# A change to a kernel

A Trainium2 kernel in raw Bass. Each change is traced through the code before it is run; then its result is given, and at the end why.

## The inputs

From the reference program:

~~~python
kernel_name = 'mk_decoder_postln_d2_seqx_r8_f0df78'
~~~

The reference program's inputs, by name, type and shape:

~~~text
x: float32 [8, 128, 512]
ctx_4096: float32 [8, 128, 512]
L0_attn_W_in: float32 [2048, 512]
L0_attn_conv_w: float32 [1024, 4]
L0_attn_conv_b: float32 [1024]
L0_attn_W_x: float32 [64, 1024]
L0_attn_W_dt: float32 [1024, 32]
L0_attn_b_dt: float32 [1024]
L0_attn_A_log: float32 [1024, 16]
L0_attn_D: float32 [1024]
L0_attn_W_out: float32 [512, 1024]
L0_ffn_qweight: int32 [512, 512]
L0_ffn_scales: float32 [512, 8]
L0_ffn_zeros: float32 [512, 8]
L0_ffn_lora_A: float32 [16, 512]
L0_ffn_lora_B: float32 [512, 16]
L0_ffn_bias: float32 [512]
L1_attn_Win: float32 [64, 512]
L1_attn_bin: float32 [64]
L1_attn_ln1_w: float32 [4, 64]
L1_attn_ln1_b: float32 [4, 64]
L1_attn_phz_re: float32 [4, 64]
L1_attn_phz_im: float32 [4, 64]
L1_attn_lc_re: float32 [4, 64]
L1_attn_lc_im: float32 [4, 64]
L1_attn_sc_lin: float32 [4, 64]
L1_attn_ln2_w: float32 [4, 64]
L1_attn_ln2_b: float32 [4, 64]
L1_attn_W1: float32 [4, 256, 64]
L1_attn_b1: float32 [4, 256]
L1_attn_W2: float32 [4, 64, 256]
L1_attn_b2: float32 [4, 64]
L1_attn_lnl_w: float32 [64]
L1_attn_lnl_b: float32 [64]
L1_attn_Wout: float32 [512, 64]
L1_attn_bout: float32 [512]
L1_xattn_Wq: float32 [512, 4096]
L1_xattn_bq: float32 [4096]
L1_xattn_Wkv: float32 [512, 2048]
L1_xattn_bkv: float32 [2048]
L1_xattn_Wo: float32 [4096, 512]
L1_xattn_bo: float32 [512]
L1_ffn_route_w: float32 [8, 512]
L1_ffn_A: float32 [8, 16, 512]
L1_ffn_Bw: float32 [8, 512, 16]
~~~

## The kernel

This version passes the check below. Parts that the changes do not touch are left out, as marked.

~~~python
from contextlib import ExitStack
import numpy as np
import concourse.bass as bass
from concourse import mybir
F32 = mybir.dt.float32
F32R = mybir.dt.float32r
I32 = mybir.dt.int32
U32 = mybir.dt.uint32
ALU = mybir.AluOpType
ACT = mybir.ActivationFunctionType
AX = mybir.AxisListType
P = 128
B = 8
L = 128
D = 512
KD = D // P
HB = B // 2
HT = HB * L
DI = 1024
MD = DI // P
# ... lines 21 to 26 stand in the diff
DEPTH, DIM, DFF = 4, 64, 256
XP_AT, BACK_AT, TR_AT, DT_AT = 10, 11, 13, 14
ROUTED_FROM = 40
EARLY = 2
KVL = 8
KV_EMPTY = (1 + 1 * KVL + 5, 1 + 2 * KVL + 5)
NKV, GQ = 8, 4
# ... lines 34 to 36 left out
_COLS = [("convw", MD * CV), ("convb", MD), ("bdt", MD), ("alog", MD * NS), ("dskip", MD),
         ("bq", NKV * GQ), ("bk", NKV), ("bv", NKV), ("ln1w", DEPTH), ("ln1b", DEPTH),
         ("ln2w", DEPTH), ("ln2b", DEPTH), ("lnlw", 1), ("lnlb", 1), ("b1", DEPTH * 2),
         ("pre", DEPTH), ("pim", DEPTH), ("lre", DEPTH), ("lim", DEPTH), ("ident", P),
# ... lines 41 to 55 left out
def fourier():
# ... lines 57 to 85 left out
    ii = cos.copy()
    ii[0] = np.cos(np.pi * t[0]) / (2 * L)
    m["o_rr"], m["o_ii"] = cos, ii
    m["o_ri"], m["o_ir"] = -sin * (fc > 0), sin * (fc > 0)
# ... lines 90 to 96 stand in the diff
        names = {}
        def sem(name):
            names[name] = ctx.enter_context(nc.semaphore(name))
            return names[name]
# ... lines 101 to 109 left out
        sb("arena_space", [P, 172 * KB])
        def part(at, size, parts=P):
            return arena[0:parts, int(at * KB):int(at * KB) + size]
        x_tok = sb("x_tok", [P, B, D])
        prm = sb("prm", [P, NPAR])
        row = sb("row", [P, NROW])
        amat = sb("amat", [P, MD * NS])
        lnst = sb("lnst", [P, B, 6])
        lnmv = sb("lnmv", [P, B, 2])
        lnve = sb("lnve", [P, B])
        lnrs = sb("lnrs", [P, B])
        halfneg = sb("halfneg", [P, 16])
        def pc(name):
            a, b = COL[name]
            return prm[:, a:b]
# ... lines 125 to 127 left out
        ident = pc("ident")
        psum = ctx.enter_context(nc.psum_tensor("psum", [P, 8 * 512], F32))
        bank = [psum[:, i * 512:(i + 1) * 512] for i in range(8)]
# ... lines 131 to 134 left out
        wqs = w_split[:, 0:12 * KB].rearrange("p (i s n) -> p i s n", i=2, s=3)
        wos = w_split[:, 12 * KB:44 * KB].rearrange("p (i s n) -> p i s n", i=2, s=8)
        xTh = part(0, KD * HT).rearrange("p (k n) -> p k n", k=KD)
        wring = part(8, 4 * 512).rearrange("p (s n) -> p s n", s=4)
# ... lines 139 to 156 stand in the diff
        dt = part(128, MD * HT).rearrange("p (m t) -> p m t", m=MD)
        g = part(144, MD * HT).rearrange("p (m t) -> p m t", m=MD)
# ... lines 159 to 165 stand in the diff
        fm = {k: four_sb[:, i, :] for i, k in enumerate(FOUR)}
        qf = part(22, D)
        m12 = part(24, 2 * D).rearrange("p (i n) -> p i n", i=2)
        negmax = part(28, KD)
# ... lines 170 to 184 left out
        qw_sb = sb("qw_sb", [P, 1, D], I32)
        lora = part(104, 2 * D, 16).rearrange("p (i n) -> p i n", i=2)
        x2T = part(112, KD * B * L).rearrange("p (k n) -> p k n", k=KD)
        rtab = part(128, DEPTH * HT).rearrange("p (l t) -> p l t", l=DEPTH)
# ... lines 189 to 191 left out
        tsm = sb("tsm", [P, 12, DEPTH])
# ... lines 193 to 195 left out
        dys = part(152, 2 * HT).rearrange("p (h t) -> p h t", h=2)
        dz = part(156, 2 * HT).rearrange("p (h t) -> p h t", h=2)
        df = part(160, 2 * 2 * HT).rearrange("p (h k t) -> p h k t", h=2, k=2)
# ... lines 199 to 201 left out
        dwout_sb = sb("dwout_sb", [DIM, D])[:, :]
        dsc = part(109, DEPTH * DIM).rearrange("p (l o) -> p l o", l=DEPTH)
        dst = sb("dst", [P, B, 6])
        dmv = sb("dmv", [P, B, 2])
        dve_ = sb("dve_", [P, B])
        drs = sb("drs", [P, B])
# ... lines 208 to 211 left out
        qT = part(80, 2 * GQ * HT).rearrange("p (s j n) -> p s j n", s=2, j=GQ)
# ... lines 213 to 217 left out
        amax = sb("amax", [P, 4])
        asum = sb("asum", [P, 2, 4])
        ainv = sb("ainv", [P, 4])
# ... lines 221 to 224 left out
        ri8 = sb("ri8", [P, 8], U32)
        rif = part(38.5, 8)
        rwt = part(38.75, 8)
        wh = part(39, P)
        whT = part(40, P)
# ... lines 230 to 236 stand in the diff
            "pad_zero", "zero_done", "amat_done", "deq_done",
# ... lines 238 to 244 stand in the diff
            "vf_done", "vri_sb", "wT_done", "wT_sb", "wf_done", "m4_done", "xat_done",
            "lora_done", "weff_done", "xTt", "xT_sb", "xbias", "ffn_done",
            "tab_a", "tab_b", "tab_c", "tab_d", "tab_e", "tab_done",
            "h0_done", "h0_read", "d_ve", "d_rs", "d_yn", "d_tr", "d_ys", "d_z", "d_conv", "d_hread", "d_yT",
# ... lines 249 to 253 left out
        S = type("S", (), ls)
        block = ctx.enter_context(nc.Block())
        def lnc(stage, b):
            if stage == 4 and b >= HB:
                return stage * B + HB + b + 1
# ... lines 259 to 264 stand in the diff
                return [(at // 4, at % 4, 2)]
            at = s - (2 * NKV * HB + 1)
            return [(HB + at - k, k, ((at % 2), 2, 3, 4 + at - k)[k]) for k in (3, 2, 1, 0) if 0 <= at - k < HB]
        SLOTS = 2 * NKV * HB + 8
        @block.sync
        def _(sp):
            def load(dst, src, s):
                sp.dma_start(dst, src).then_inc(s, 16)
            load(prm[:, :], par, S.par_in)
            for h in range(2):
                if h:
                    sp.wait_ge(S.y_done, MD)
                for k in range(KD):
                    load(xTh[:, k, :], xT[h, :, k, :], (S.xT_in0, S.xT_in1, S.xT_in2, S.xT_in3)[k])
                    if k == 0:
                        load(wring[:, 0, :], win[0], S.w_in0)
                for m in range(1, 16):
                    i = h * 16 + m
                    if m >= 4:
                        sp.wait_ge(S.wi_lo, i - 3)
                    load(wring[:, i % 4, :], win[m], (S.w_in0, S.w_in1, S.w_in2, S.w_in3)[i % 4])
                    if i == 5:
                        load(wx_sb, wx, S.wx_in)
                        load(wdt_sb, wdt, S.wx_in)
                        load(row[:, :], rows.partition_broadcast(P), S.row_in)
# ... lines 290 to 307 stand in the diff
            load(ctx_sb, ctxtok, S.ctxtok_in)
            load(four_sb, four, S.four_in)
            for i, t in enumerate((sc, ze)):
                for half in range(2):
                    load(sz[64 * half:64 * half + 64, i, :, :], t[half].partition_broadcast(64), S.sz_in)
            load(lora[:, 0, :], loraA, S.lora_in)
            load(lora[:, 1, :], loraBT, S.lora_in)
            load(ctxT_sb, ctxT, S.ctxT_in)
            for k in range(KD):
                if k:
                    sp.wait_ge(S.deq_done, k)
                load(qw_sb[:, 0, :], qw[k], S.qw_in)
            sp.wait_ge(S.weff_done, KD)
            load(dw2_sb, dw2, S.dwt_in)
            load(dwin_sb, dwin, S.dwt_in)
            load(dwout_sb, dwout, S.dwt_in)
            load(dw1_sb, dw1, S.dwt_in)
            load(wv_sb, wv, S.wv_in)
            for i in range(NKV):
                if i >= 2:
                    sp.wait_ge(S.kv_ps, 2 * (i - 1))
                load(wk_sb[:, i % 2, :], wk[i], (S.wk_in0, S.wk_in1)[i % 2])
            sp.wait_ge(S.d_conv, 2 * DEPTH)
            NT = 2 * NKV * GQ
            AHEAD = 6
            for i in range(NT + AHEAD):
                if i < NT:
                    if i >= 2:
                        sp.wait_ge(S.wq_lo, i - 1)
                    load(wq_sb[:, i % 2, :], wq[i // GQ % NKV, :, (i % GQ) * 512:(i % GQ + 1) * 512],
                         (S.wq_in0, S.wq_in1)[i % 2])
                o = i - AHEAD
                if o >= 0:
                    if o >= 3:
                        sp.wait_ge(S.wo_lo, o - 2)
                    if o == ROUTED_FROM - 5:
                        sp.wait_ge(S.av_ps, NKV * HB)
                        load(ra_sb, ra, S.ra_in)
                        load(bw_sb, bwT, S.ra_in)
                    load(wo_sb[:, o % 3, :], wo[o // GQ % NKV, :, o % GQ, :], (S.wo_in0, S.wo_in1, S.wo_in2)[o % 3])
            for b in range(B):
                sp.wait_ge(S.x_done, lnc(5, b))
                sp.dma_start(out[b], x_tok[:, b, :]).then_inc(S.stored, 16)
            sp.wait_ge(S.stored, 16 * B)
        @block.tensor
        def _(pe):
            mm = nc.tensor.matmul
            def mm3(o, l, r, start, stop):
                mm(o, l[0], r[0], start=start, stop=False)
                mm(o, l[0], r[1], start=False, stop=False)
                return mm(o, l[1], r[0], start=False, stop=stop)
            def in_proj(h, m):
                i = h * 16 + m
                pe.wait_ge(S.wi_lo, i + 1)
# ... lines 362 to 370 left out
                last.then_inc(S.inproj, 1)
            for h in range(2):
# ... lines 373 to 376 left out
                for k in range(MD):
                    last = mm(bank[3][0:SSM, :], wx_sb[:, k, :], u[:, k, :], start=(k == 0), stop=(k == MD - 1))
# ... lines 379 to 382 left out
                for b in range(HB):
                    last = nc.tensor.transpose(bank[2][:, b * SSM:(b + 1) * SSM], ssmc[:, b * L:(b + 1) * L],
                                               ident[0:SSM, 0:SSM])
# ... lines 386 to 389 left out
                for b in range(HB):
                    last = nc.tensor.transpose(bank[3][0:SSM, b * L:(b + 1) * L], ssmn[:, b, :], ident)
# ... lines 392 to 395 left out
                for m in range(MD):
                    i = h * MD + m
                    if m >= 4:
                        pe.wait_ge(S.dt_relu, i - 3)
                    last = mm(bank[4 + m % 4][:, :], wdt_sb[:, m * P:(m + 1) * P], ssmT[0:RK, :],
                              start=True, stop=True)
                    last.then_inc(S.dt_proj, 1)
# ... lines 403 to 420 stand in the diff
                    if b >= 2:
                        pe.wait_ge(S.x_sum, lnc(0, h * HB + b - 2))
                    for k in range(MD):
                        last = mm(bank[b % 2][:, :], g[:, k, b * L:(b + 1) * L], wout_sb[:, k, :],
                                  start=(k == 0), stop=(k == MD - 1))
                    last.then_inc(S.wout_done, 1)
            def spectra(b):
                if b == 0:
# ... lines 429 to 431 left out
                    pe.wait_ge(S.y_done, 2 * MD)
                if b >= 1:
                    pe.wait_ge(S.m12_done, b)
                mm(bank[1][:, :], fm["q"], ctx_sb[:, b, :], start=True, stop=True)
                mm(bank[2][:, :], fm["k_swap"], ctx_sb[:, b, :], start=True, stop=True).then_inc(S.kf_done, 1)
                pe.wait_ge(S.x_done, lnc(0, b))
                mm(bank[0][:, :], fm["q"], x_tok[:, b, :], start=True, stop=True).then_inc(S.qf_done, 1)
            def correlate(b):
# ... lines 440 to 442 left out
                for t in range(KD):
                    o = bank[3][:, t * P:(t + 1) * P]
                    mm(o, m12[:, 0, t * P:(t + 1) * P], fm["c_re"], start=True, stop=False)
                    last = mm(o, m12[:, 1, t * P:(t + 1) * P], fm["c_im"], start=False, stop=True)
                last.then_inc(S.corr, 1)
            def weights(b):
                if b >= 1:
                    pe.wait_ge(S.m4_done, b)
                mm(bank[5][:, :], fm["v_re"], ctx_sb[:, b, :], start=True, stop=True)
                mm(bank[6][:, :], fm["v_im"], ctx_sb[:, b, :], start=True, stop=True).then_inc(S.vf_done, 1)
                pe.wait_ge(S.wn_done, b + 1)
                for t in range(KD):
                    last = nc.tensor.transpose(bank[4][:, t * P:(t + 1) * P], wn[:, b % 2, t * P:(t + 1) * P], ident)
# ... lines 456 to 458 left out
                mm(bank[5][:, :], fm["w_re"], wT, start=True, stop=True)
                mm(bank[6][:, :], fm["w_im"], wT, start=True, stop=True).then_inc(S.wf_done, 1)
            def aggregate(b):
# ... lines 462 to 464 left out
                for i, k in enumerate(("o_rr", "o_ri", "o_ir", "o_ii")):
                    last = mm(bank[7][:, :], fm[k], m4[:, i, :], start=(i == 0), stop=(i == 3))
# ... lines 467 to 469 left out
            for b in range(B):
# ... lines 471 to 475 left out
                else:
# ... lines 477 to 480 left out
                    for k in range(KD):
                        mm(bank[1 + k][:, :], lora[:, 0, k * P:(k + 1) * P], lora[:, 1, :],
                           start=True, stop=True).then_inc(S.lora_done, 1)
                aggregate(b)
            def turn(stage, b, n, bk):
# ... lines 486 to 488 left out
                for k in range(KD):
                    last = nc.tensor.transpose(bank[bk][:, k * P:(k + 1) * P], x_tok[:, b, k * P:(k + 1) * P], ident)
# ... lines 491 to 493 left out
            for b in range(B):
# ... lines 495 to 499 left out
                for k in range(KD):
                    last = mm(bank[2 + b % 2][:, :], x2T[:, k, b * L:(b + 1) * L], weff[:, k, :],
# ... lines 502 to 615 left out
            def routed(b, step, bk):
# ... lines 617 to 633 left out
                elif step == 2:
                    pe.wait_ge(S.r_wh, b + 1)
                    nc.tensor.transpose(bank[bk][:, 0:P], wh, ident).then_inc(S.wh_ps, 1)
                else:
                    pe.wait_ge(S.whT_done, b + 1)
                    mm(bank[bk][:, :], whT, bw_sb, start=True, stop=True).then_inc(S.rf_ps, 1)
# ... lines 640 to 700 left out
        def _(act):
            def av(o, i, f, **k):
                return nc.scalar.activation(o, i, f, **k)
# ... lines 704 to 709 left out
            av(amat[:, :], pc("alog"), ACT.Exp).then_inc(S.amat_done, 1)
            def split_in(i):
# ... lines 712 to 714 left out
                if i >= 3:
                    act.wait_ge(S.inproj, i - 2)
                av(win_s[:, 0, i % 3, :], wring[:, i % 4, :], ACT.Identity).then_inc(S.wi_hi, 1)
            for h in range(2):
                def silu_u(m):
                    act.wait_ge(S.conv_done, h * MD + m + 1)
                    av(u[:, m, :], conv[:, m % 2, :], ACT.Silu).then_inc(S.u_done, 1)
                if h:
                    act.wait_ge(S.y_done, MD)
                for k in range(KD):
# ... lines 725 to 727 left out
                    av(xin[:, 0, k, :], xTh[:, k, :], ACT.Identity).then_inc(S.xs_hi, 1)
                split_in(h * 16 + 1)
                def in_out(m):
                    if m + 2 < 16:
                        split_in(h * 16 + m + 2)
                    act.wait_ge(S.inproj, h * 16 + m + 1)
                    if m < MD:
                        if m >= 2:
                            act.wait_ge(S.conv_done, h * MD + m - 1)
                        av(xpad[:, m % 2, :, CV - 1:], bank[m % 2][:, :].rearrange("p (b t) -> p b t", b=HB),
                           ACT.Identity).then_inc(S.in_evac, 1)
                        if m >= 1:
                            silu_u(m - 1)
                    else:
                        if m == MD:
                            silu_u(MD - 1)
                        av(g[:, m - MD, :], bank[m % 2][:, :], ACT.Silu).then_inc(S.in_evac, 1)
# ... lines 745 to 747 left out
                av(ssmc, bank[3][0:SSM, :], ACT.Identity).then_inc(S.xp_sb, 1)
# ... lines 749 to 751 left out
                av(ssmsq, bank[2][:, 0:HB * SSM], ACT.Square).then_inc(S.ssm_sq, 1)
# ... lines 753 to 755 left out
                av(ssmT[:, :], bank[3][0:SSM, :], ACT.Identity).then_inc(S.ssmT_sb, 1)
                for m in range(TR_AT, DT_AT):
                    in_out(m)
                def exp_dt(m):
                    act.wait_ge(S.dt_abs, h * MD + m + 1)
                    av(dt[:, m, :], dt[:, m, :], ACT.Exp, scale=-1.0).then_inc(S.dt_exp, 1)
                def ln_dt(m):
                    act.wait_ge(S.dt_w, h * MD + m + 1)
                    av(sp_w[:, m, :], sp_w[:, m, :], ACT.Ln).then_inc(S.dt_ln, 1)
                for m in range(MD):
                    act.wait_ge(S.dt_proj, h * MD + m + 1)
                    av(dt[:, m, :], bank[4 + m % 4][:, :], ACT.Abs, bias=pc("bdt")[:, m:m + 1]).then_inc(S.dt_abs, 1)
                for m in range(EARLY):
                    exp_dt(m)
                for m in range(EARLY):
                    ln_dt(m)
                for m in range(DT_AT, 16):
                    in_out(m)
# ... lines 774 to 802 stand in the diff
            def spectra(b):
                act.wait_ge(S.qf_done, b + 1)
                if b >= 1:
                    act.wait_ge(S.m12_done, b)
                av(qf, bank[0][:, :], ACT.Identity).then_inc(S.qf_sb, 1)
            def weights(b):
                act.wait_ge(S.rep_done, b + 1)
                for t in range(KD):
                    last = av(ee[:, t * P:(t + 1) * P], bank[3][:, t * P:(t + 1) * P], ACT.Exp, bias=negmax[:, t:t + 1])
                last.then_inc(S.ee_done, 1)
            def products(b):
# ... lines 814 to 816 left out
                av(vri[:, 0, :], bank[5][:, :], ACT.Identity)
                av(vri[:, 1, :], bank[6][:, :], ACT.Identity).then_inc(S.vri_sb, 1)
                act.wait_ge(S.wT_done, b + 1)
                av(wT, bank[4][:, :], ACT.Identity).then_inc(S.wT_sb, 1)
# ... lines 821 to 828 left out
            def turned(b, n, bk):
                act.wait_ge(S.xTt, n + 1)
                av(x2T[:, :, b * L:(b + 1) * L], bank[bk][:, :].rearrange("p (k t) -> p k t", k=KD),
                   ACT.Identity).then_inc(S.xT_sb, 1)
# ... lines 833 to 836 left out
            def keys_values(at):
                if at in KV_EMPTY:
                    return
                n = at - sum(at > e for e in KV_EMPTY)
                act.wait_ge(S.kv_ps, n + 1)
                o = bank[3 + 4 * (n % 2)][:, :]
                if n < 2 * NKV:
                    av(KT[:, n // 2, (n % 2) * HT:(n % 2 + 1) * HT], o, ACT.Identity,
                       bias=pc("bk")[:, n // 2:n // 2 + 1]).then_inc(S.kv_sb, 1)
                else:
                    b, c = (n - 2 * NKV) // 2, n % 2
                    av(V[:, b, c * 512:(c + 1) * 512], o, ACT.Identity).then_inc(S.kv_sb, 1)
            def split_q(n):
                if n < 2 * NKV * GQ:
# ... lines 851 to 853 left out
                    av(wqs[:, 0, n % 3, :], wq_sb[:, n % 2, :], ACT.Identity).then_inc(S.wq_hi, 1)
            keys_values(0)
            for l in range(DEPTH + 1):
# ... lines 857 to 861 left out
                if l < DEPTH:
                    for h in range(2):
                        act.wait_ge(S.d_tr, 4 * l + h + 1)
                        av(dys[:, h, :], bank[4 * h][:, :], ACT.Silu, scale=pc("ln1w")[:, l:l + 1],
                           bias=pc("ln1b")[:, l:l + 1]).then_inc(S.d_ys, 1)
# ... lines 867 to 869 left out
                wn_, bn_ = (pc("ln2w")[0:DIM, l:l + 1], pc("ln2b")[0:DIM, l:l + 1]) if l < DEPTH else \
                    (pc("lnlw")[0:DIM, :], pc("lnlb")[0:DIM, :])
                for h in range(2):
                    act.wait_ge(S.d_tr, 4 * l + (2 if l < DEPTH else 0) + h + 1)
                    av(dys[0:DIM, h, :], bank[4 * h][0:DIM, :], ACT.Identity, scale=wn_, bias=bn_).then_inc(S.d_yT, 1)
                    if l < DEPTH:
                        keys_values(1 + KVL * l + 4 + h)
                if l < DEPTH:
                    for h in range(2):
                        act.wait_ge(S.d_f1, 2 * l + h + 1)
                        for k in range(2):
                            last = av(df[:, h, k, :], bank[4 * h + 2 * k][:, :], ACT.Silu,
                                      bias=pc("b1")[:, 2 * l + k:2 * l + k + 1])
# ... lines 883 to 886 left out
            def split_o(n):
# ... lines 888 to 890 left out
                av(wos[:, 0, n % 8, :], wo_sb[:, n % 3, :], ACT.Identity).then_inc(S.wo_hi, 1)
            def turned_half(h, b, bk):
# ... lines 893 to 896 left out
                av(xs[:, 0, :, b * L:(b + 1) * L], bank[bk][:, :].rearrange("p (k t) -> p k t", k=KD),
                   ACT.Identity).then_inc(S.x4_hi, 1)
            for b in range(HB):
                turned_half(0, b, b % 2)
            def query_out(v, j):
# ... lines 902 to 904 left out
                av(qT[:, v % 2, j, :], bank[0][:, :], ACT.Identity,
                   bias=pc("bq")[:, (v % NKV) * GQ + j:(v % NKV) * GQ + j + 1]).then_inc(S.q_sb, 1)
            def routed(b, step, bk):
                if step == 0:
# ... lines 909 to 911 left out
                    av(x5T[:, b % 2, :, :], bank[bk][:, :].rearrange("p (k t) -> p k t", k=KD),
                       ACT.Identity).then_inc(S.xT_sb, 1)
                else:
# ... lines 915 to 917 left out
                    av(whT, bank[bk][:, 0:P], ACT.Identity).then_inc(S.whT_done, 1)
# ... lines 919 to 921 left out
            for s in range(SLOTS):
                v, b = s // HB, s % HB
                if s < NU * HB:
                    act.wait_ge(S.p_es, s + 1)
                    av(pe_[:, s % 2, :], pe_[:, s % 2, :], ACT.Exp, scale=SQ).then_inc(S.p_exp, 1)
# ... lines 927 to 932 left out
                if 1 <= s <= NU * HB:
# ... lines 934 to 937 left out
                    av(pT[:, r % 2, :], bank[2][:, :], ACT.Identity).then_inc(S.t_sb, 1)
                if 2 <= s < NU * HB + 2:
# ... lines 940 to 944 left out
                    av(osp[:, 0, r % 3, :], bank[3][:, :], ACT.Identity,
                       bias=pc("bv")[:, rv % NKV:rv % NKV + 1]).then_inc(S.o_hi, 1)
# ... lines 947 to 953 left out
        def _(pool):
            gp = nc.gpsimd
# ... lines 956 to 960 left out
            def pad(h):
                gp.memset(xpad[:, :, :, 0:CV - 1], 0.0).then_inc(S.pad_zero, 1)
            link(gp.memset(halfneg[:, :], -0.5))
            pad(0)
            def rest_of(out_, whole, hi, ready, value, done):
                pool.wait_ge(ready, value)
                gp.tensor_tensor(out_, whole, hi.bitcast(F32), ALU.subtract).then_inc(done, 1)
            for h in range(2):
                if h:
                    pool.wait_ge(S.y_done, MD)
                    pad(1)
                for m in range(16):
                    i = h * 16 + m
                    rest_of(win_s[:, 1, i % 3, :], wring[:, i % 4, :], win_s[:, 0, i % 3, :], S.wi_hi, i + 1, S.wi_lo)
                    if m == BACK_AT + 1:
                        pool.wait_ge(S.ssm_ve, h + 1)
                        gp.tensor_tensor(ssm_rs[:, 0:3 * HB], ssm_ms[:, 0:3 * HB], halfneg[:, 0:3 * HB],
                                         ALU.pow).then_inc(S.ssm_rs, 1)
                def base(m):
                    pool.wait_ge(S.dt_relu, h * MD + m + 1)
                    pool.wait_ge(S.dt_w, h * MD + m + 1)
# ... lines 982 to 999 stand in the diff
                for b in range(h * HB, (h + 1) * HB):
                    rstd(pool, 0, b)
            pool.wait_ge(S.sz_in, 64)
            for k in range(KD):
                pool.wait_ge(S.qw_in, 16 * (k + 1))
                link(gp.tensor_copy(weff[:, k, :], qw_sb[:, 0, :]))
                link(gp.tensor_tensor(weff[:, k, :], weff[:, k, :], sz[:, 1, k, :], ALU.subtract))
                gp.tensor_tensor(weff[:, k, :], weff[:, k, :], sz[:, 0, k, :], ALU.mult).then_inc(S.deq_done, 1)
                rstd(pool, 1, k)
            mod, ta, tb = tsm[:, 8, :], tsm[:, 2, :], tsm[:, 3, :]
            def table_start():
                pool.wait_ge(S.tab_e, 1)
                pool.wait_ge(S.wout_done, 2 * HB)
                gp.memset(ctab[:, :, 0:1], 1.0)
                gp.memset(stab[:, :, 0:1], 0.0)
                gp.tensor_copy(ctab[:, :, 1:2], ta.unsqueeze(2))
                link(gp.tensor_copy(stab[:, :, 1:2], tb.unsqueeze(2)))
            def table_round(k):
                sh = [P, DEPTH, k]
                cl, sl = ctab[:, :, 1:k + 1], stab[:, :, 1:k + 1]
                ck, sk = ctab[:, :, k:k + 1].to_broadcast(sh), stab[:, :, k:k + 1].to_broadcast(sh)
                cn, sn = ctab[:, :, k + 1:2 * k + 1], stab[:, :, k + 1:2 * k + 1]
                t0, t1 = ttmp[:, 0, :, 0:k], ttmp[:, 1, :, 0:k]
                gp.tensor_tensor(cn, cl, ck, ALU.mult)
                gp.tensor_tensor(t0, sl, sk, ALU.mult)
                gp.tensor_tensor(sn, sl, ck, ALU.mult)
                link(gp.tensor_tensor(t1, cl, sk, ALU.mult))
                gp.tensor_tensor(cn, cn, t0, ALU.subtract)
                link(gp.tensor_tensor(sn, sn, t1, ALU.add))
            def table_end():
                link(gp.memset(rtab.rearrange("p l (b t) -> p (l b) t", b=HB)[:, :, 0:1], 0.0))
                gp.tensor_tensor(dsc, rw("scl").rearrange("p (l o) -> p l o", l=DEPTH),
                                 pc("twoI").unsqueeze(1).to_broadcast([P, DEPTH, DIM]), ALU.mult).then_inc(S.tab_done, 1)
# ... lines 1033 to 1038 left out
            link(gp.tensor_copy(ctab[DIM:P, :, :], stab[DIM:P, :, :]))
            def bias(b, n, name):
                pool.wait_ge(S.xTt, n + 1)
                gp.tensor_tensor(x_tok[:, b, :], x_tok[:, b, :], rw(name), ALU.add).then_inc(S.xbias, 1)
            bias(0, 0, "fbias")
            for b in range(B):
# ... lines 1045 to 1047 left out
                if b < DEPTH:
                    link(gp.tensor_copy(rtab[:, b, :], mod[:, b:b + 1].to_broadcast([P, HT])))
# ... lines 1050 to 1056 left out
            for i in range(2 * (2 * DEPTH + 1)):
                pool.wait_ge(S.d_ve, i + 1)
                h = i % 2
                gp.tensor_tensor(drs[:, h * HB:(h + 1) * HB], dve_[:, h * HB:(h + 1) * HB], halfneg[:, 0:HB],
# ... lines 1061 to 1081 left out
        def _(dve):
# ... lines 1083 to 1088 left out
            def tables():
# ... lines 1090 to 1119 left out
                lr, li = pc("lre"), pc("lim")
# ... lines 1121 to 1144 left out
            v.memset(zeros[:, :], 0.0).then_inc(S.zero_done, 1)
            dve.wait_ge(S.par_in, 16)
            dve.wait_ge(S.amat_done, 1)
            link(v.tensor_scalar(amat[:, :], amat[:, :], -1.0, None, ALU.mult))
            for h in range(2):
# ... lines 1150 to 1154 left out
                for m in range(MD):
# ... lines 1156 to 1159 left out
                    w = pc("convw")[:, m * CV:(m + 1) * CV]
                    link(v.tensor_scalar(acc, xpad[:, m % 2, :, 0:L], w[:, 0:1], pc("convb")[:, m:m + 1],
# ... lines 1162 to 1170 left out
                link(v.tensor_reduce(ssm_ss[:, 0:4 * HB], ssmsq.rearrange("p (a c) -> p a c", c=NS), AX.X, ALU.add))
# ... lines 1172 to 1175 left out
                link(v.tensor_scalar(ms[:, :, 0:1], ms[:, :, 0:1], 1.0 / RK, 1e-6, ALU.mult, ALU.add))
                v.tensor_scalar(ms[:, :, 1:3], ss[:, :, 2:4], 1.0 / NS, 1e-6, ALU.mult, ALU.add).then_inc(S.ssm_ve, 1)
                dve.wait_ge(S.ssm_rs, h + 1)
                pb = bank[2][:, 0:HB * SSM].rearrange("p (b c) -> p b c", b=HB)
                for i, (a, b_) in enumerate(((0, RK), (RK, RK + NS), (RK + NS, SSM))):
                    ins = v.tensor_tensor(ssmn[:, :, a:b_], pb[:, :, a:b_], rs[:, :, i:i + 1].to_broadcast([P, HB, b_ - a]),
# ... lines 1182 to 1186 left out
                for m in range(MD):
                    dve.wait_ge(S.dt_abs, h * MD + m + 1)
                    v.tensor_scalar(sp_r[:, m, :], bank[4 + m % 4][:, :], pc("bdt")[:, m:m + 1], 0.0,
                                    ALU.add, ALU.max).then_inc(S.dt_relu, 1)
                def one_plus(m):
                    dve.wait_ge(S.dt_exp, h * MD + m + 1)
                    v.tensor_scalar(sp_w[:, m, :], dt[:, m, :], 1.0, None, ALU.add).then_inc(S.dt_w0, 1)
                    dve.wait_ge(S.dt_w0, h * MD + m + 1)
                    v.scalar_tensor_tensor(out=dt[:, m, :], in0=sp_w[:, m, :], scalar=1.0, in1=dt[:, m, :],
                                           op0=ALU.subtract, op1=ALU.subtract).then_inc(S.dt_w, 1)
                def step_size(m):
                    dve.wait_ge(S.dt_ln, h * MD + m + 1)
# ... lines 1199 to 1247 stand in the diff
                    ln_a(0, b, bank[b % 2][:, :], S.wout_done, b + 1)
                    if b > h * HB:
                        ln_b(0, b - 1)
                ln_b(0, (h + 1) * HB - 1)
            link(v.memset(m9, -BIG))
            def spectra(b):
# ... lines 1254 to 1257 left out
                v.tensor_tensor(m12, qf.unsqueeze(1).to_broadcast([P, 2, D]),
                                psum[:, D:3 * D].rearrange("p (i n) -> p i n", i=2), ALU.mult).then_inc(S.m12_done, 1)
            def topk(b):
# ... lines 1261 to 1266 left out
                v.tensor_scalar(negmax.unsqueeze(2), mx8.rearrange("p (t n) -> p t n", t=KD)[:, :, 0:1], -1.0, None,
# ... lines 1268 to 1288 left out
                v.tensor_tensor(wn[:, b % 2, :].rearrange("p (t n) -> p t n", t=KD),
                                rep2.rearrange("p (t n) -> p t n", t=KD),
                                winv[:, 0:KD].unsqueeze(2).to_broadcast([P, KD, P]), ALU.mult).then_inc(S.wn_done, 1)
            def products(b):
# ... lines 1293 to 1296 left out
                v.tensor_tensor(m4[:, 0:2, :], vri, bank[5][:, :].unsqueeze(1).to_broadcast([P, 2, D]), ALU.mult)
                v.tensor_tensor(m4[:, 2:4, :], vri, bank[6][:, :].unsqueeze(1).to_broadcast([P, 2, D]),
# ... lines 1299 to 1324 left out
            for h in range(2):
                dve.wait_ge(S.h0_done, h + 1)
                hs = slice(h * HB, (h + 1) * HB)
                v.tensor_tensor(dh[:, hs, :], bank[4 + h][:, 0:HB * DIM].rearrange("p (b c) -> p b c", b=HB),
                                rw("bin").unsqueeze(1).to_broadcast([P, HB, DIM]), ALU.add).then_inc(S.h0_read, 1)
# ... lines 1330 to 1399 left out
            def soft_a(s):
# ... lines 1401 to 1405 left out
                v.tensor_tensor(pe_[:, s % 2, :].rearrange("p (j m) -> p j m", j=GQ), ps,
                                amax[:, :].unsqueeze(2).to_broadcast(sh), ALU.subtract).then_inc(S.p_es, 1)
# ... lines 1408 to 1427 left out
            def route(b):
# ... lines 1429 to 1436 left out
                v.tensor_tensor(wh.rearrange("p (e r) -> p e r", e=8), bank[2][:, 0:P].rearrange("p (e r) -> p e r", e=8),
                                rwt.unsqueeze(2).to_broadcast([P, 8, 16]), ALU.mult).then_inc(S.r_wh, 1)
# ... lines 1439 to 1523 left out
~~~

## The check

Each version is built for the chip and then run in the instruction-level simulator with its race detector on. The run must end, and the outputs must be finite and agree with the reference within bounds. A version can fail by a data race, a semaphore race, a deadlock, NaN or inf, wrong values, a read of memory that it has not written, or a refusal by the build. The simulator fills memory that was never written with NaN and refuses most reads of bytes that still belong to an earlier tile. The race detector takes semaphore waits and drains, with what follows from them, as order. Queue order serves between TensorE's matmuls and transposes, except in the row-tile case below; on another engine it does not order a compute instruction's write after an earlier compute instruction's read, whatever the distance. It also counts as data races, when nothing orders them, two engines on one PSUM bank and 32-partition quadrant, reads included; two matmuls from different row tiles of one tiling mode into one bank and quadrant; and two Pool instructions in which different Q7 cores both read or both write the same 16 partitions, the cores being counted from each operand's start partition. A wait on an engine's compute instruction covers its earlier compute instructions. Most reads of SBUF or PSUM bytes last written under another tensor's name are refused, padding included.

## Change 1, to the kernel above

~~~diff
--- before.py
+++ after.py
@@ -21,6 +21,7 @@
 NS = 16
 NG = 2
 GS = NS // NG
+MP = MD // 2
 RK = 32
 SSM = RK + 2 * NS
 CV = 4
@@ -90,7 +91,7 @@
     return np.ascontiguousarray(np.stack([m[k] for k in FOUR], 1).astype(np.float32))
 def decoder_kernel(nc, xT, xtok, ctxT, ctxtok, par, rows, four, win, wx, wdt, wout, qw, sc, ze,
                    loraA, loraBT, dwin, dw1, dw2, dwout, wq, wk, wv, wo, ra, bwT, out):
-    scratch = nc.dram_tensor("bc_scratch", [2, 2 * NS, HT], F32, kind="Internal").ap()
+    scratch = nc.dram_tensor("bc_scratch", [2, NS, HT], F32, kind="Internal").ap()
     with ExitStack() as ctx:
         def sb(name, shape, dt=F32):
             return ctx.enter_context(nc.sbuf_tensor(name, shape, dt))
@@ -139,18 +140,19 @@
         xpad = part(16, 2 * HB * (L + CV - 1)).rearrange("p (s b n) -> p s b n", s=2, b=HB)
         conv = part(21, 2 * HT).rearrange("p (s n) -> p s n", s=2)
         ssmsq = part(26, HB * SSM)
-        ssmn = part(27, HB * SSM).rearrange("p (b c) -> p b c", b=HB)
+        ssmn = part(60, HB * SSM).rearrange("p (b c) -> p b c", b=HB)
         ssmc = part(29, HT, SSM)
         ssm_ss = part(28, 64)
         ssm_ms = part(28.5, 16)
         ssm_rs = part(28.75, 16)
         Brep = part(0, NS * HT).rearrange("p (n t) -> p n t", n=NS)
-        Crep = part(32, NS * HT).rearrange("p (n t) -> p n t", n=NS)
-        dA = psum[:, 0:3 * NG * HT].rearrange("p (s n t) -> p s n t", s=3, n=NG)
+        dA = psum[:, 0:3 * HT].rearrange("p (s t) -> p s t", s=3)
+        hT = psum[:, 3 * HT:6 * HT].rearrange("p (s b e d) -> p s b e d", s=3, b=2, e=2)
         skip = sb("skip", [P, 2, P])
-        zeros = sb("zeros", [P, NG * HB])
-        bu = part(80, 2 * NG * HT).rearrange("p (s n t) -> p s n t", s=2, n=NG)
-        prod = part(88, 2 * NG * HT).rearrange("p (s n t) -> p s n t", s=2, n=NG)
+        zeros = sb("zeros", [P, 3 * HB])
+        bu = part(40, 4 * NG * HT).rearrange("p (s n t) -> p s n t", s=4, n=NG)
+        hst = part(88, 4 * HT).rearrange("p (s t) -> p s t", s=4)
+        hTs = part(32, 2 * HB * 2 * P).rearrange("p (s b e d) -> p s b e d", s=2, b=HB, e=2)
         sp_w = part(64, MD * HT).rearrange("p (m t) -> p m t", m=MD)
         sp_r = part(96, MD * HT).rearrange("p (m t) -> p m t", m=MD)
         u = part(112, MD * HT).rearrange("p (m t) -> p m t", m=MD)
@@ -159,7 +161,7 @@
         wout_sb = dt
         wx_sb = part(160, MD * SSM).rearrange("p (k o) -> p k o", k=MD)
         wdt_sb = part(162, DI, RK)
-        dtu = part(166, 2 * HT).rearrange("p (s n) -> p s n", s=2)
+        dtu = part(80, 4 * HT).rearrange("p (s n) -> p s n", s=4)
         ssmT = sb("ssmT", [SSM, HT])
         ctx_sb = part(0, B * D).rearrange("p (b d) -> p b d", b=B)
         four_sb = part(16, len(FOUR) * P).rearrange("p (i n) -> p i n", i=len(FOUR))
@@ -230,7 +232,7 @@
         x5T = part(42, 2 * D).rearrange("p (s k t) -> p s k t", s=2, k=KD)
         ls = {n: sem(n) for n in (
             "par_in", "row_in", "xtok_in", "wx_in", "xT_in0", "xT_in1", "xT_in2", "xT_in3", "w_in0", "w_in1", "w_in2", "w_in3",
-            "bc_out", "b_in0", "b_in1", "b_in2", "b_in3", "c_in0", "c_in1", "c_in2", "c_in3", "wout_in",
+            "bc_out", "b_in0", "b_in1", "b_in2", "b_in3", "wout_in",
             "ctxtok_in", "four_in", "ctxT_in", "sz_in", "qw_in", "lora_in", "dwt_in", "wk_in0", "wk_in1",
             "wv_in", "wq_in0", "wq_in1", "wo_in0", "wo_in1", "wo_in2", "ra_in", "stored",
             "dve_chain", "act_chain", "pool_chain",
@@ -238,7 +240,7 @@
             "xs_hi", "xs_lo", "wi_hi", "wi_lo", "wq_hi", "wq_lo", "wo_hi", "wo_lo", "o_hi", "x4_hi", "x4_lo",
             "inproj", "in_evac", "conv_done", "u_done", "xp_done", "xp_sb", "ssm_done", "ssm_sq", "ssm_ve", "ssm_rs", "ssm_norm",
             "ssmT_done", "ssmT_sb", "dt_proj", "dt_abs", "dt_exp", "dt_relu", "dt_w0", "dt_w", "dt_base", "dt_ln", "skip_done",
-            "dt_done", "dtu_done", "dA_done", "bu_done", "scan_done", "prod_done", "ysum", "y_done",
+            "dt_done", "dtu_done", "dA_done", "bu_done", "scan_done", "h_turned", "h_act", "h_dve", "y_open", "ysum", "y_done",
             "wout_done",
             "x_sum", "ln_ve", "ln_rs", "x_done",
             "kf_done", "qf_done", "qf_sb", "m12_done", "corr", "rep_done", "ee_done", "wn_done",
@@ -259,6 +261,12 @@
             if stage == 5 and b < HB:
                 return stage * B - HB + b + 1
             return stage * B + b + 1
+        def by_dve(k, c):
+            return c == 1 and k % 4 == 3
+        def weighed(k, c):
+            if by_dve(k, c):
+                return S.h_dve, k // 4 + 1
+            return S.h_act, 2 * k - k // 4 + c + 1
         def routed_at(s):
             at = s - ROUTED_FROM
             if 0 <= at < 4 * HB:
@@ -290,18 +298,14 @@
                     if i == 10:
                         load(x_tok[:, :, :], xtok, S.xtok_in)
                 sp.wait_ge(S.ssmT_sb, h + 1)
-                sp.dma_start(scratch[h], ssmT[RK:SSM, :]).then_inc(S.bc_out, 16)
+                sp.dma_start(scratch[h], ssmT[RK:RK + NS, :]).then_inc(S.bc_out, 16)
                 sp.wait_ge(S.bc_out, 16 * (h + 1))
-                for c, (dst, s) in enumerate(((Brep, (S.b_in0, S.b_in1, S.b_in2, S.b_in3)),
-                                              (Crep, (S.c_in0, S.c_in1, S.c_in2, S.c_in3)))):
-                    for q in range(4):
-                        if c == 0 and q == 1:
-                            sp.wait_ge(S.wi_lo, 16 * (h + 1))
-                        if c == 1 and q == 0:
-                            sp.wait_ge(S.inproj, 16 * (h + 1))
-                        src = scratch[h, c * NS + q * 4:c * NS + (q + 1) * 4, :]
-                        load(dst[:, q * 4:(q + 1) * 4, :].rearrange("p n t -> p (n t)"),
-                             src.rearrange("n t -> (n t)").partition_broadcast(P), s[q])
+                for q in range(4):
+                    if q == 1:
+                        sp.wait_ge(S.wi_lo, 16 * (h + 1))
+                    load(Brep[:, q * 4:(q + 1) * 4, :].rearrange("p n t -> p (n t)"),
+                         scratch[h, q * 4:(q + 1) * 4, :].rearrange("n t -> (n t)").partition_broadcast(P),
+                         (S.b_in0, S.b_in1, S.b_in2, S.b_in3)[q])
                 for m in range(MD):
                     sp.wait_ge(S.y_done, h * MD + m + 1)
                     load(wout_sb[:, m, :], wout[m], S.wout_in)
@@ -403,18 +407,41 @@
                 for m in range(DT_AT, 16):
                     in_proj(h, m)
                 pe.wait_ge(S.dt_relu, MD * (h + 1))
-                for m in range(MD):
-                    if h * MD + m >= 2:
-                        pe.wait_ge(S.y_done, h * MD + m - 1)
-                    pe.wait_ge(S.skip_done, h * MD + m + 1)
-                    mm(bank[6 + m % 2][:, :], skip[:, m % 2, :], u[:, m, :], start=True, stop=False)
-                    for q in range(GS):
-                        i = (h * MD + m) * GS + q
-                        pe.wait_ge(S.prod_done, i + 1)
-                        for n in range(NG):
-                            last = mm(bank[6 + m % 2][:, :], ident, prod[:, i % 2, n, :],
-                                      start=False, stop=(q == GS - 1 and n == NG - 1))
-                        last.then_inc(S.ysum, 1)
+                def turn_state(k, e):
+                    pe.wait_ge(S.scan_done, 2 * k + e + 1)
+                    for c in range(2):
+                        at = 2 * k + c
+                        if at >= 3 and e == 0:
+                            pe.wait_ge(*weighed((at - 3) // 2, (at - 3) % 2))
+                        for b in range(2 * c, 2 * c + 2):
+                            last = nc.tensor.transpose(hT[:, at % 3, b % 2, e, :],
+                                                       hst[:, (2 * k + e) % 4, b * L:(b + 1) * L], ident)
+                        if e or c:
+                            last.then_inc(S.h_turned, 1)
+                def sum_state(k):
+                    n = k % NS
+                    if n == 0:
+                        for e in range(2):
+                            m = (k // NS) % MP * 2 + e
+                            i = k // NS * 2 + e
+                            if i >= 2:
+                                pe.wait_ge(S.y_done, i - 1)
+                            pe.wait_ge(S.skip_done, i + 1)
+                            mm(bank[6 + e][:, :], skip[:, e, :], u[:, m, :],
+                               start=True, stop=False).then_inc(S.y_open, 1)
+                    for b in range(HB):
+                        if b % 2 == 0:
+                            pe.wait_ge(*weighed(k, b // 2))
+                        for e in range(2):
+                            last = mm(bank[6 + e][:, b * L:(b + 1) * L], hTs[:, k % 2, b, e, :], ident, start=False,
+                                      stop=(n == NS - 1 and b == HB - 1), is_transpose=True)
+                    last.then_inc(S.ysum, 1)
+                for k in range(h * MP * NS, (h + 1) * MP * NS):
+                    turn_state(k, 0)
+                    if k > h * MP * NS:
+                        sum_state(k - 1)
+                    turn_state(k, 1)
+                sum_state((h + 1) * MP * NS - 1)
                 pe.wait_ge(S.y_done, MD * (h + 1))
                 pe.wait_ge(S.wout_in, 16 * MD * (h + 1))
                 for b in range(HB):
@@ -774,29 +801,53 @@
                 act.wait_ge(S.dt_relu, MD * (h + 1))
                 act.wait_ge(S.zero_done, 1)
                 act.wait_ge(S.in_evac, 16 * (h + 1))
-                for m in range(MD):
-                    if m >= 2:
-                        act.wait_ge(S.ysum, (h * MD + m - 1) * GS)
-                    av(skip[:, m % 2, :], ident, ACT.Identity, scale=pc("dskip")[:, m:m + 1]).then_inc(S.skip_done, 1)
-                    for q in range(GS):
-                        i = (h * MD + m) * GS + q
-                        if q == 0:
-                            act.wait_ge(S.dt_done, h * MD + m + 1)
-                        if i >= 3:
-                            act.wait_ge(S.prod_done, i - 2)
-                        av(dA[:, i % 3, :, :].rearrange("p n (b t) -> p (n b) t", b=HB)[:, :, 0:1],
-                           zeros[:, :].unsqueeze(2), ACT.Identity)
-                        for n in range(NG):
-                            c = m * NS + q * NG + n
-                            last = av(dA[:, i % 3, n, :].rearrange("p (b t) -> p b t", b=HB)[:, :, 1:],
-                                      dt[:, m, :].rearrange("p (b t) -> p b t", b=HB)[:, :, 1:],
-                                      ACT.Exp, scale=amat[:, c:c + 1])
-                        last.then_inc(S.dA_done, 1)
-                        if m == 0 and q + EARLY < MD:
-                            exp_dt(q + EARLY)
-                    if m == 0:
-                        for k in range(EARLY, MD):
-                            ln_dt(k)
+                av(psum[:, 0:3 * HT].rearrange("p (s t) -> p s t", t=L)[:, :, 0:1], zeros[:, :].unsqueeze(2), ACT.Identity)
+                def decay(i):
+                    k, e = i // 2, i % 2
+                    m, n = (k // NS) % MP * 2 + e, k % NS
+                    if n == 0:
+                        act.wait_ge(S.dt_done, h * MD + m + 1)
+                    if i >= 3:
+                        act.wait_ge(S.scan_done, i - 2)
+                    c = m * NS + n
+                    av(dA[:, i % 3, :].rearrange("p (b t) -> p b t", b=HB)[:, :, 1:],
+                       dt[:, m, :].rearrange("p (b t) -> p b t", b=HB)[:, :, 1:],
+                       ACT.Exp, scale=amat[:, c:c + 1]).then_inc(S.dA_done, 1)
+                def skip_of(j, e):
+                    i = h * MD + 2 * j + e
+                    if i >= 2:
+                        act.wait_ge(S.y_open, i - 1)
+                    av(skip[:, e, :], ident, ACT.Identity,
+                       scale=pc("dskip")[:, 2 * j + e:2 * j + e + 1]).then_inc(S.skip_done, 1)
+                def weigh(k):
+                    for c in range(2):
+                        if by_dve(k, c):
+                            continue
+                        act.wait_ge(S.h_turned, 3 * k + 2 + c)
+                        if k >= 2 and c == 0:
+                            act.wait_ge(S.ysum, k - 1)
+                        for b in range(2 * c, 2 * c + 2):
+                            last = av(hTs[:, k % 2, b, :, :], hT[:, (2 * k + c) % 3, b % 2, :, :], ACT.Identity,
+                                      scale=ssmn[:, b, RK + NS + k % NS:RK + NS + k % NS + 1])
+                        last.then_inc(S.h_act, 1)
+                first = h * MP * NS
+                for e in range(2):
+                    skip_of(0, e)
+                for i in range(2 * first, 2 * first + 2):
+                    decay(i)
+                for k in range(first, first + MP * NS):
+                    for e in range(2):
+                        if 2 * (k + 1) + e < 2 * (first + MP * NS):
+                            decay(2 * (k + 1) + e)
+                    weigh(k)
+                    if k - first < MD - EARLY:
+                        exp_dt(k - first + EARLY)
+                    if k - first == MD - EARLY:
+                        for m in range(EARLY, MD):
+                            ln_dt(m)
+                    if k % NS == 2 and k - first >= NS:
+                        for e in range(2):
+                            skip_of((k - first) // NS, e)
                 if h == 0:
                     act.wait_ge(S.tab_a, 1)
                     av(tsm[:, 8, :], tsm[:, 7, :], ACT.Tanh).then_inc(S.tab_b, 1)
@@ -982,18 +1033,23 @@
                     gp.tensor_tensor(sp_r[:, m, :], sp_r[:, m, :], dt[:, m, :], ALU.subtract).then_inc(S.dt_base, 1)
                 for m in range(EARLY):
                     base(m)
-                for m in range(MD):
-                    pool.wait_ge(S.dtu_done, h * MD + m + 1)
+                pool.wait_ge(S.inproj, 16 * (h + 1))
+                for j in range(MP):
                     for q in range(GS):
-                        i = (h * MD + m) * GS + q
-                        if EARLY <= m * GS + q - 1 < MD:
-                            base(m * GS + q - 1)
-                        if m == 0:
-                            pool.wait_ge((S.b_in0, S.b_in1, S.b_in2, S.b_in3)[q * NG // 4], 16 * (h + 1))
-                        if i >= 2:
-                            pool.wait_ge(S.scan_done, i - 1)
-                        gp.tensor_tensor(bu[:, i % 2, :, :], dtu[:, m % 2, :].unsqueeze(1).to_broadcast([P, NG, HT]),
-                                         Brep[:, q * NG:(q + 1) * NG, :], ALU.mult).then_inc(S.bu_done, 1)
+                        for e in range(2):
+                            i = (((h * MP + j) * GS) + q) * 2 + e
+                            if q == 0:
+                                pool.wait_ge(S.dtu_done, h * MD + 2 * j + e + 1)
+                            if j == 0 and EARLY <= 2 * q + e < MD:
+                                base(2 * q + e)
+                            if j == 0 and e == 0:
+                                pool.wait_ge((S.b_in0, S.b_in1, S.b_in2, S.b_in3)[q * NG // 4], 16 * (h + 1))
+                            if i >= 4:
+                                k = i // 2 - 2
+                                pool.wait_ge(S.scan_done, 2 * (k * NG + NG - 1) + e + 1)
+                            gp.tensor_tensor(bu[:, i % 4, :, :],
+                                             dtu[:, (h * MD + 2 * j + e) % 4, :].unsqueeze(1).to_broadcast([P, NG, HT]),
+                                             Brep[:, q * NG:(q + 1) * NG, :], ALU.mult).then_inc(S.bu_done, 1)
                 if h == 0:
                     pool.wait_ge(S.tab_c, 1)
                     gp.tensor_tensor(tsm[:, 5, :], tsm[:, 4, :], halfneg[:, 0:DEPTH], ALU.pow).then_inc(S.tab_d, 1)
@@ -1199,49 +1255,52 @@
                     dve.wait_ge(S.dt_base, h * MD + m + 1)
                     v.tensor_tensor(dt[:, m, :], sp_r[:, m, :], sp_w[:, m, :], ALU.add).then_inc(S.dt_done, 1)
                 def step_in(m):
-                    if h * MD + m >= 2:
-                        dve.wait_ge(S.bu_done, (h * MD + m - 1) * GS)
-                    dve.wait_ge(S.dt_done, h * MD + m + 1)
-                    v.tensor_tensor(dtu[:, m % 2, :], dt[:, m, :], u[:, m, :], ALU.mult).then_inc(S.dtu_done, 1)
-                def c_times(i):
-                    q = i % GS
-                    if (i // GS) % MD == 0:
-                        dve.wait_ge((S.c_in0, S.c_in1, S.c_in2, S.c_in3)[q * NG // 4], 16 * (h + 1))
-                    if i >= 2:
-                        dve.wait_ge(S.ysum, i - 1)
-                    dve.wait_ge(S.scan_done, i + 1)
-                    v.tensor_tensor(prod[:, i % 2, :, :], dA[:, i % 3, :, :], Crep[:, q * NG:(q + 1) * NG, :],
-                                    ALU.mult).then_inc(S.prod_done, 1)
+                    i = h * MD + m
+                    if i >= 4:
+                        dve.wait_ge(S.bu_done, (i // 2 - 2) * 2 * GS + 2 * (GS - 1) + i % 2 + 1)
+                    dve.wait_ge(S.dt_done, i + 1)
+                    v.tensor_tensor(dtu[:, i % 4, :], dt[:, m, :], u[:, m, :], ALU.mult).then_inc(S.dtu_done, 1)
+                def weigh(k):
+                    dve.wait_ge(S.h_turned, 3 * k + 3)
+                    dve.wait_ge(S.ysum, k - 1)
+                    for b in range(2, HB):
+                        last = v.tensor_scalar(hTs[:, k % 2, b, :, :], hT[:, (2 * k + 1) % 3, b % 2, :, :],
+                                               ssmn[:, b, RK + NS + k % NS:RK + NS + k % NS + 1], None, ALU.mult)
+                    last.then_inc(S.h_dve, 1)
                 def scan(i):
+                    k, e = i // 2, i % 2
                     dve.wait_ge(S.dA_done, i + 1)
-                    dve.wait_ge(S.bu_done, i + 1)
-                    d = dA[:, i % 3, :, :].rearrange("p n t -> p (n t)")
-                    v.tensor_tensor_scan(d, d, bu[:, i % 2, :, :].rearrange("p n t -> p (n t)"), 0.0,
+                    dve.wait_ge(S.bu_done, k // NG * 2 + e + 1)
+                    if k >= 2:
+                        dve.wait_ge(S.h_turned, 3 * (k - 2) + (3 if e else 1))
+                    v.tensor_tensor_scan(hst[:, i % 4, :], dA[:, i % 3, :], bu[:, (k // NG * 2 + e) % 4, k % NG, :], 0.0,
                                          ALU.mult, ALU.add).then_inc(S.scan_done, 1)
                 def finish_y(m):
-                    dve.wait_ge(S.ysum, (h * MD + m + 1) * GS)
+                    dve.wait_ge(S.ysum, (h * MP + m // 2 + 1) * NS)
                     v.tensor_tensor(g[:, m, :], bank[6 + m % 2][:, :], g[:, m, :], ALU.mult).then_inc(S.y_done, 1)
                 for m in range(EARLY):
                     one_plus(m)
-                step_size(0)
-                step_in(0)
-                step_size(1)
-                scan(h * MD * GS)
-                for m in range(MD):
-                    for q in range(GS):
-                        i = (h * MD + m) * GS + q
-                        if i + 1 < (h + 1) * MD * GS:
-                            scan(i + 1)
-                        if m == 0 and q + EARLY < MD:
-                            one_plus(q + EARLY)
-                        if q == 1 and 1 <= m < MD - 1:
-                            step_size(m + 1)
-                        if q == 3 and m + 1 < MD:
-                            step_in(m + 1)
-                        if q == 5 and m >= 1:
-                            finish_y(m - 1)
-                        c_times(i)
-                finish_y(MD - 1)
+                for m in range(2):
+                    step_size(m)
+                    step_in(m)
+                first = h * MP * NS
+                for k in range(first, first + MP * NS):
+                    j, n = (k - first) // NS, k % NS
+                    scan(2 * k)
+                    if k > first and by_dve(k - 1, 1):
+                        weigh(k - 1)
+                    scan(2 * k + 1)
+                    if k - first < MD - EARLY:
+                        one_plus(k - first + EARLY)
+                    if n in (2, 3) and j >= 1:
+                        finish_y(2 * (j - 1) + n - 2)
+                    if n in (9, 11) and j + 1 < MP:
+                        step_size(2 * (j + 1) + (n - 9) // 2)
+                    if n in (10, 12) and j + 1 < MP:
+                        step_in(2 * (j + 1) + (n - 10) // 2)
+                weigh(first + MP * NS - 1)
+                for m in range(MD - 2, MD):
+                    finish_y(m)
                 if h == 0:
                     plc = tables()
                 for b in range(h * HB, (h + 1) * HB):
~~~

### Trace

**Step 1. Hunks, in order.**
- Adds `MP = MD // 2` (4); `scratch` shrinks to [2, 16, 512].
- Layout: `ssmn` moves 27 to 60; `Crep` and `prod` go; `dA` becomes three one-bank slots (banks 0-2); new `hT` in banks 3-5; `zeros` [P, 12]; `bu` 4 slots at 40; new `hst` 4 slots at 88, `hTs` at 32; `dtu` 4 slots at 80.
- Semaphores: `c_in*` and `prod_done` go; `h_turned`, `h_act`, `h_dve`, `y_open` come. New helpers `by_dve`, `weighed`.
- SP: only B goes through scratch.
- PE: `turn_state`, `sum_state` replace the identity sums.
- ACT: one zero write, then `decay`, `skip_of`, `weigh`.
- Pool: `bu` per pair of channel blocks, after `inproj`.
- DVE: out-of-place `scan`, part of `weigh`, `finish_y` moved.

**Step 2. Bytes.** KB is 256 floats. `hTs` 2048 floats: 32-40. `bu` 4096: 40-56. `ssmn` 256: 60-61. `dtu` 2048: 80-88. `hst` 2048: 88-96. These are disjoint from each other and from `sp_w` 64-80, `sp_r` 96-112, `Brep` 0-32. The lines placing `xin` and `win_s` are left out. Bytes 32-64 held `Crep` behind `inproj`; now Pool waits `S.inproj, 16 * (h + 1)` before `bu`, and `hTs` follows `h_turned`, which PE raises after its projections. Whether `ssmn` at 60 meets either left-out tile cannot be read here.

**Step 3. Removed C path.** `ssmn` keeps C with time on partitions, column `RK + NS + n`, which suits a scale on the transposed state. Does the h = 1 rewrite overtake readers? DVE's `finish_y` waits the full `ysum`, and PE reached that through `weighed`, so the ACT readers are done.

**Step 4. dA and scan.** The zero write covers 12 columns over banks 0-2, `t = 0` of each sequence; `decay` writes only 1 to 127, and `scan` no longer writes `dA`, so the zeros persist. `decay(i)` waits `scan_done` i-2, that is scan i-3, the slot's last reader. Correct.

**Step 5. Counts.** `h_turned` rises by three per k: 3k+1 after e = 0, 3k+2 and 3k+3 after e = 1's two halves. `weigh` waits 3k+2+c, right. `hst` slot (2k+e)%4 is reused two k later, and the wait 3(k-2)+1 or +3 matches. `h_act` for (k, c) is 2k - k//4 + c + 1; at k = 3, c = 0 this is 7, after six earlier increments, right. `h_dve` is k//4 + 1, right.

**Step 6. PSUM.** Chunk at = 2k+c uses bank 3 + at%3, and PE waits for chunk at-3 to be weighed before writing it. Y banks 6 and 7 open with `skip` at `start=True`. The back-transposes use `start=False, is_transpose=True` on fp32. Do those accumulate? The Trainium skill's PSUM page denies accumulation only to 1- and 2-byte transposes and says that an fp32 transpose sets the bit. A 4-byte one adding is consistent with that, though not said outright.

**Step 7. First trips on PE.** Order: turn(0,0), turn(0,1), turn(1,0), sum(0), turn(1,1), turn(2,0), sum(1), and so on. sum(0) needs `skip_done` 1 and 2; ACT issues both before its loop. It needs `h_act` 1 and 2 from weigh(0), which needs `h_turned` 2 and 3, from turn(0,1), already issued. At k = 3, DVE weighs after scan(8) in trip k = 4. scan(8) needs `h_turned` 7, from turn(2,0), and the `weigh` needs `h_turned` 12, from turn(3,1), which precedes sum(3). These trips run.

**Step 8. Change of pair, k = 16.** sum(16) has n = 0 and stands in PE's trip k = 17, after turn(17,0) and before turn(17,1). For e = 0, i = 2: it waits `y_done` 1 and `skip_done` 3. For e = 1, i = 3: `y_done` 2 and `skip_done` 4. With PE there, `h_turned` has 17*3 + 1 = 52.

Who raises `skip_done` to 3? ACT's `if k % NS == 2 and k - first >= NS:` calls `skip_of` in trip k = 18, after `weigh(k)` in the same trip. weigh(18) with c = 0 is ACT's (18%4 = 2) and opens with `act.wait_ge(S.h_turned, 3 * k + 2 + c)`, which is 56. Counts 53 and 54 come from turn(17,1); 55 and 56 from turn(18,0) and turn(18,1). All follow sum(16) on PE.

So ACT waits for `h_turned` 56 while PE waits for `skip_done` 3, whose only source lies behind ACT's wait. Even ACT's weigh(17), wanting 53, is already stuck. Could `skip_done` be higher from elsewhere? The printed code increments it only in `skip_of`, twice before the loop. The cycle stands.

**Step 9. y_done beside it.** finish_y(0) comes in DVE's trip k = 18 after scan(37), which needs `h_turned` 3*16 + 3 = 51, present. Its `ysum` 16 comes from sum(15), issued before turn(16,1). Its `dA` would be decay(37), in ACT's trip k = 17 ahead of weigh(17), so that is reached. `y_done` 1 therefore arrives.

finish_y(1) comes in trip k = 19 after scan(39), which waits `h_turned` 3*17 + 3 = 54. That comes from turn(17,1), behind sum(16), which for e = 1 wants `y_done` 2. This is a second cycle, independent of the skip one: even with `skip_done` at 4, PE and DVE would hold each other.

**Step 10. Remaining places.** Pool: `bu` slot i%4 waits for both scans of two pairs earlier, e.g. i = 4, k = 0 waits `scan_done` 3, which is scan(2), the last reader of slot 0. Right. `dtu` slot i%4 waits the matching `bu_done`: i = 4 wants 15, the last e = 0 product of pair 0, right. `base(2 * q + e)` for m from 2 to 7 matches exp trips k = 0 to 5 and `ln_dt` at k = 6; ACT's decays there use only dt 0 and 1. `hTs[k % 2]` is rewritten after `ysum` k-1, the sum of k-2. No wait there breaks the cycle.

**Step 11. Weighing.** The hang is met in half 0 at the first change of pair and does not depend on timing, since every wait in it sits in fixed program order on its queue. The left-out placement of `xin` and `win_s` and the accumulating fp32 transpose are lesser doubts. The forecast is that PE stops in sum_state(16), ACT in weigh(17) and DVE soon after, and the run deadlocks.

Verdict before the run: it deadlocks (chance of passing: 3 in 100).

### Result

The version deadlocked.

~~~text
DeadlockException: Deadlock detected!
simulate(): machine quiescent with 19 timeline(s) still parked — deadlock:
  core 0 I-100: parked on SemWait { wait: SyncWait { sync_type: semaphore, id: 185, ant_name: Some("y_done"), wait_mode: sem_ge_imm, wait_value: Some(2), wait_reg: None }, receive_overhead_ns: 0 }
  core 0 I-11130: parked on SemWait { wait: SyncWait { sync_type: semaphore, id: 179, ant_name: Some("scan_done"), wait_mode: sem_ge_imm, wait_value: Some(39), wait_reg: None }, receive_overhead_ns: 35 }
  core 0 I-1114: parked on SemWait { wait: SyncWait { sync_type: semaphore, id: 174, ant_name: Some("skip_done"), wait_mode: sem_ge_imm, wait_value: Some(3), wait_reg: None }, receive_overhead_ns: 29 }
[cut]
~~~

## Trying a fix

Steps 8 and 9 found both cycles. By the counts, `skip_done` 3 belongs to PE in `sum_state(16)`, `y_done` 2 to SP before `wout[1]`, and `scan_done` 39 to Pool at i = 22. The listing is cut. Both suppliers must move earlier.

~~~diff
--- before.py
+++ after.py
@@ -846,7 +846,7 @@
                         for m in range(EARLY, MD):
                             ln_dt(m)
-                    if k % NS == 2 and k - first >= NS:
+                    if k % NS == 2 and k - first < (MP - 1) * NS:
                         for e in range(2):
-                            skip_of((k - first) // NS, e)
+                            skip_of((k - first) // NS + 1, e)
                 if h == 0:
                     act.wait_ge(S.tab_a, 1)
@@ -1293,6 +1293,6 @@
                     if k - first < MD - EARLY:
                         one_plus(k - first + EARLY)
-                    if n in (2, 3) and j >= 1:
-                        finish_y(2 * (j - 1) + n - 2)
+                    if n in (1, 2) and j >= 1:
+                        finish_y(2 * (j - 1) + n - 1)
                     if n in (9, 11) and j + 1 < MP:
                         step_size(2 * (j + 1) + (n - 9) // 2)
~~~

ACT now writes the next pair's `skip` in trip 2 of the current pair, after `y_open` frees it. `finish_y` runs in trips 17 and 18, before `scan(38)`, needing only `ysum` 16 and scans up to 37. Each half still counts eight of both. The later pairs and half 1 repeat the pattern. What remains is what the hang hid: the accumulating fp32 transposes, left-out placements and races. A pass is likelier than not. Chance of passing: 71 in 100.

The patched version passed the check.

The run confirms that the two moves together end the deadlock and that the values agree; neither hunk ran alone, nor was the patched version run on a chip. The patch cures the fault and keeps the change; it gives up a trip of slack before each non-final `finish_y`. "Both suppliers must move earlier" is too strong: PE could instead run `sum_state(16)` after `turn_state(17, 1)`, open the banks with its transposes and add the skip matmul in a later trip. Putting `sum_state(16)` off together with its skip matmul would not do, since ACT's `weigh(18)` waits for `ysum` 17 ahead of `skip_of`.

## Why change 1 failed

Each queue runs in program order, so a wait whose only supplier stands behind a wait on the waiter's own later work never ends. That follows from the code's queue order, and it holds for `skip_done` and `y_done` alike. Before the change, ACT issued each block's skip ahead of that block's decays, waiting only on `ysum` of older blocks, and PE waited for `y_done` of the block before last. A chip would hang too: the Trainium skill's page on debugging hangs lists an unsatisfiable set of semaphore waits as a cause.

The trace in hindsight. The forecast was right, by the true cause, and step 8 decided it. One phrase there, "ACT waits for `h_turned` 56", is wrong as the place where ACT parks: it parks at 53 in `weigh(17)`, as that step's later sentence says.

Step 9's second cycle recounts correctly. It was not run by itself, and the patched version removes both cycles at once.

Step 2's doubt over the left-out `xin` and `win_s` and step 6's inference about accumulating fp32 transposes are settled for the simulator by the patched version, which keeps both.

To carry over. When a software-pipelined loop carries work for a new block, run each engine's queue through the block change and check that whatever the consumer waits for is issued before the producer's first wait on something that, directly or through another queue, stands behind that consumer's wait.
